# A change to a kernel

A Trainium2 kernel in raw Bass. Each change is traced through the code before it is run; then its result is given, and at the end why.

## The inputs

From the reference program:

~~~python
kernel_name = 'mk_cond_resid_d2_seqx_r4_6ac598'
_drawn_inputs = setup_inputs
def setup_inputs(seed: int=0):
    np.random.seed(seed)
    _w = jnp.asarray
    def _rec_inputs():
        import jax
        import jax.numpy as jnp
        _rk = jax.random.key(seed)
        x = 7.22e-05 + 1 * jax.random.normal(jax.random.fold_in(_rk, 1), (16, 256, 512), jnp.float32)
        _lenS = 256 - jax.random.randint(jax.random.fold_in(_rk, 7), (16,), 0, max(1, 256 // 4) + 1, jnp.int32)
        _lenS2 = 256 - jax.random.randint(jax.random.fold_in(_rk, 8), (16,), 0, max(1, 256 // 4) + 1, jnp.int32)
        cond_2048 = jax.random.bernoulli(jax.random.fold_in(_rk, 11), 0.5063, (16, 512)).astype(jnp.float32)
        return (x, cond_2048)
    x, cond_2048 = _rec_inputs()
    def _L0_cond_setup():
        import jax, jax.numpy as jnp
        import numpy as np
        NH = 8
        NEG = -1e+30
        key = jax.random.key(seed)
        k1, k2, k3, k4 = jax.random.split(key, 4)
        B, D, T = (4, 256, 512)
        x = jax.random.normal(k1, (B, D, T), dtype=jnp.float32)
        mask = jax.random.randint(k2, (B, T), 0, 2).astype(jnp.float32)
        lim = float(np.sqrt(6.0 / (D + D)))
        Wq = jax.random.uniform(k3, (D, D), dtype=jnp.float32, minval=-lim, maxval=lim)
        Wo = jax.random.uniform(k4, (D, D), dtype=jnp.float32, minval=-lim, maxval=lim)
        return {'x': x, 'mask': mask, 'Wq': Wq, 'Wo': Wo}
    _L0_cond_all = _L0_cond_setup()
    _L0_cond_in = {k: v for k, v in _L0_cond_all.items() if k in ('Wq', 'Wo')}
    del _L0_cond_all
    def _L1_cond_setup():
        import jax, jax.numpy as jnp
        import numpy as np
        B, T, D = (16, 128, 512)
        key = jax.random.key(seed)
        k0, k1, k2, k3 = jax.random.split(key, 4)
        scale = 1.0 / np.sqrt(D)
        return {'initial_state': jax.random.normal(k0, (B, D), jnp.float32), 'inputs': jax.random.normal(k1, (B, T, D), jnp.float32), 'W_ih': jax.random.normal(k2, (D, 3 * D), jnp.float32) * scale, 'W_hh': jax.random.normal(k3, (D, 3 * D), jnp.float32) * scale, 'b_ih': jnp.zeros((3 * D,), jnp.float32), 'b_hh': jnp.zeros((3 * D,), jnp.float32)}
    _L1_cond_all = _L1_cond_setup()
    _L1_cond_in = {k: v for k, v in _L1_cond_all.items() if k in ('W_ih', 'W_hh', 'b_ih', 'b_hh')}
    del _L1_cond_all
    return {'x': x, 'cond_2048': cond_2048, 'L0_cond_Wq': _L0_cond_in['Wq'], 'L0_cond_Wo': _L0_cond_in['Wo'], 'L1_cond_W_ih': _L1_cond_in['W_ih'], 'L1_cond_W_hh': _L1_cond_in['W_hh'], 'L1_cond_b_ih': _L1_cond_in['b_ih'], 'L1_cond_b_hh': _L1_cond_in['b_hh']}
def setup_inputs(seed=0):
    import zlib
    import numpy as np
    out = dict(_drawn_inputs(seed))
    spreads = {'L1_cond_b_ih': (0.0, 0.1), 'L1_cond_b_hh': (0.0, 0.1)}
    factors = {}
    for name, (base, spread) in spreads.items():
        noise = np.random.default_rng([zlib.crc32(name.encode()), seed]).standard_normal(out[name].shape)
        drawn = base * np.exp(spread * noise) if base else spread * noise
        out[name] = jnp.asarray(drawn.astype(out[name].dtype))
    for name, factor in factors.items():
        out[name] = (out[name] * factor).astype(out[name].dtype)
    return out
~~~

## The kernel

This version passes the check below. Lines that stand in the diff are not repeated here, as marked.

~~~python
from contextlib import ExitStack
import concourse.bass as bass
from concourse import mybir
F32 = mybir.dt.float32
BF16 = mybir.dt.bfloat16
ALU = mybir.AluOpType
ACT = mybir.ActivationFunctionType
AX = mybir.AxisListType
P = 128
B = 16
D = 256
T = 512
NH = 8
DK = D // NH
HG = P // DK
NG = NH // HG
GROUPS = B * NG
KT = T // P
TILES = KT * HG
# ... lines 20 to 25 stand in the diff
CHUNKS = D // CH
CB = CH * B
FILL = 7
EVAC = [3, 5, 7]
GATES = 3
STACKED = 16 * (12 + 2)
PLACED = 16 * 2
# ... lines 33 to 41 stand in the diff
        return ctx.enter_context(nc.psum_tensor(name, [P, 512], F32))
    def sem(name):
        return ctx.enter_context(nc.semaphore(name))
    wq = sb("wq", [P, NG, D])
    wo = sb("wo", [P, NG, D])
    x_proj = sb("x_proj", [P, NG, T])
    x_res = sb("x_res", [P, NG, T])
    mask_cols = sb("mask_cols", [P, T])
    mask_rows = sb("mask_rows", [B, T])
    live = sb("live", [B, T], BF16)
    dead = sb("dead", [B, T], BF16)
    q_all = sb("q_all", [P, T])
    q_live = sb("q_live", [P, T])
    q_rest = sb("q_rest", [P, T])
# ... lines 56 to 65 stand in the diff
    diag = sb("diag", [HG * KT, KT, P])
    max_rows = sb("max_rows", [HG * KT, KT, P])
    max_hi = sb("max_hi", [HG * KT, KT, P], BF16)
    max_lo = sb("max_lo", [HG * KT, KT, P], BF16)
    ones = sb("ones", [P, DK])
    sums = sb("sums", [P, T])
    raw = sb("raw", [P, T])
    inv_sum = sb("inv_sum", [P, T])
    context = [sb(f"context_{g}", [P, T]) for g in range(NG)]
    peek = [ps(f"peek_{i}") for i in range(2)]
    score = [ps(f"score_{i}") for i in range(2)]
    pv = ps("pv")
    psum_p = ps("psum_p")
    small = ps("small")
    final = ps("final")
    const_in, x_in, mask_in, xres_in = sem("const_in"), sem("x_in"), sem("mask_in"), sem("xres_in")
    mrow_in, live_made, dead_made, mrow_out = sem("mrow_in"), sem("live_made"), sem("dead_made"), sem("mrow_out")
    ones_made = sem("ones_made")
    q_done, q_copied, q_masked = sem("q_done"), sem("q_copied"), sem("q_masked")
    hi_made, rest_made, mid_made, lo_made, rest2_made = (sem("hi_made"), sem("rest_made"), sem("mid_made"),
                                                         sem("lo_made"), sem("rest2_made"))
    stacked = sem("stacked")
    v_turned, v_copied = sem("v_turned"), sem("v_copied")
    peek_done, peek_used = sem("peek_done"), sem("peek_used")
    max_turned, max_spread, maxhi_made, maxlo_made, max_in = (sem("max_turned"), sem("max_spread"),
                                                              sem("maxhi_made"), sem("maxlo_made"), sem("max_in"))
    score_done, probs_made = sem("score_done"), sem("probs_made")
    round_done, inv_made, context_made = sem("round_done"), sem("inv_made"), sem("context_made")
# ... lines 94 to 131 stand in the diff
                (q_mid, mid_made, ((keys1, 1), (qrys1, 2), (keys2, 1), (qrys2, 1))),
                (q_lo, lo_made, ((keys1, 3), (qrys2, 0))),
# ... lines 134 to 174 stand in the diff
        pool.wait_ge(live_made, 1)
# ... lines 176 to 230 stand in the diff
        dve.wait_ge(mrow_in, 16)
        dve.tensor_copy(live[:, :], mask_rows[:, :]).then_inc(live_made, 1)
# ... lines 233 to 390 stand in the diff
    cond = sb("cond", [P, P])
    xc = [sb(f"xc_{c}", [P, KF, CB]) for c in range(2)]
    gi = [sb(f"gi_{c}", [P, GATES, KF, CH, B]) for c in range(2)]
    sum_r, sum_n, sum_z = sb("sum_r", [P, P]), sb("sum_n", [P, P]), sb("sum_z", [P, P])
    cond_turned = sb("cond_turned", [P, P])
    r_pre, r_gate, hn, rhn, n_pre, n_gate, z_pre, z_gate, diff, zdiff = (
        sb(name, [P, KF, B]) for name in ("r_pre", "r_gate", "hn", "rhn", "n_pre", "n_gate",
                                          "z_pre", "z_gate", "diff", "zdiff"))
    y = sb("y", [P, KF, CB])
    y_rows = sb("y_rows", [P, T])
    rn = ps("rn")
# ... lines 402 to 407 stand in the diff
    xc_made, gi_summed, gi_made = sem("xc_made"), sem("gi_summed"), sem("gi_made")
    rn_done, z_done, r_turned, n_turned, z_turned = (
        sem("rn_done"), sem("z_done"), sem("r_turned"), sem("n_turned"), sem("z_turned"))
    rpre_made, hn_made, r_made, rhn_made, npre_made, n_made = (
        sem("rpre_made"), sem("hn_made"), sem("r_made"), sem("rhn_made"), sem("npre_made"), sem("n_made"))
    zpre_made, z_made, diff_made, zdiff_made = sem("zpre_made"), sem("z_made"), sem("diff_made"), sem("zdiff_made")
    y_made, y_done, y_copied, y_out = sem("y_made"), sem("y_done"), sem("y_copied"), sem("y_out")
    out_d = io["out"].rearrange("b t f -> t b f")
    block = ctx.enter_context(nc.Block())
    def chunked(eng, chunk):
        chunk(0, 0)
        chunk(1, 1)
        with eng.Fori(1, CHUNKS // 2 - 1) as pair:
            chunk(2 * pair, 0)
            chunk(2 * pair + 1, 1)
        chunk(CHUNKS - 2, 0)
        chunk(CHUNKS - 1, 1)
    def is_first(c):
        return isinstance(c, int) and c == 0
    def is_last(c):
        return isinstance(c, int) and c == CHUNKS - 1
    def batches(sums):
        return sums[:, :].rearrange("p (k b) -> p k b", k=KF)[:, :, 0:B]
    def old_state(side, s):
        if s:
            return state[side][:, :, s - 1, :]
# ... lines 434 to 439 stand in the diff
            sp.wait_ge(y_copied, c + 1)
            sp.dma_start(out_d[bass.ds(c * CH, CH), :, :], y_rows[:, :]).then_inc(y_out, 16)
        chunked(sp, chunk)
        sp.wait_ge(y_out, 16 * CHUNKS)
    @block.gpsimd
    def _(pool):
        pool.memset(cond[:, :], 0.0).then_inc(zeroed, 1)
        pool.wait_ge(zeroed, 1)
        for k in range(KF):
            pool.dma_start(cond[DK * k:DK * k + B, :],
                           io["mask"].rearrange("b (k j u) -> b k j u", k=KF, j=KF)[:, :, k, :]).then_inc(cond_in, 16)
        def fetch(c, side):
            pool.tensor_copy(xc[side][:, :, :].rearrange("p k (t b) -> p k t b", t=CH),
                             xT[:, :, bass.ds(c * CH, CH), :]).then_inc(xc_made, 1)
        fetch(0, 0)
        def chunk(c, side):
            if not is_last(c):
                wait(pool, gi_made, GATES * c)
                wait(pool, y_made, c)
                fetch(c + 1, 1 - side)
            pool.wait_ge(state_made, c * CH + CH + 1)
            pool.wait_ge(xc_made, c + 1)
            wait(pool, y_done, c)
            pool.tensor_tensor(y[:, :, :], state[side][:, :, :, :].rearrange("p k s b -> p k (s b)"),
                               xc[side][:, :, :], ALU.add).then_inc(y_made, 1)
        chunked(pool, chunk)
    @block.scalar
    def _(act):
        def copy_y(c):
            act.wait_ge(y_done, c + 1)
            wait(act, y_out, 16 * c)
            act.activation(y_rows[:, :], y_turned[:, :], ACT.Copy).then_inc(y_copied, 1)
        def chunk(c, side):
            for s in range(CH):
                t = c * CH + s
                act.wait_ge(rpre_made, t + 1)
                act.activation(r_gate[:, :, :], r_pre[:, :, :], ACT.Sigmoid).then_inc(r_made, 1)
                act.wait_ge(npre_made, t + 1)
                act.activation(n_gate[:, :, :], n_pre[:, :, :], ACT.Tanh).then_inc(n_made, 1)
                act.wait_ge(zpre_made, t + 1)
                act.activation(z_gate[:, :, :], z_pre[:, :, :], ACT.Sigmoid).then_inc(z_made, 1)
                if s == 2 and not is_first(c):
                    copy_y(c - 1)
        chunked(act, chunk)
        copy_y(CHUNKS - 1)
    @block.vector
    def _(dve):
        dve.memset(rn[:, :], 0.0).then_inc(psum_zeroed, 1)
        dve.memset(z[:, :], 0.0).then_inc(psum_zeroed, 1)
        dve.wait_ge(b_in, 32)
        dve.tensor_tensor(bias_i[:, 0:2 * KF], bias_i[:, 0:2 * KF], bias_h[:, 0:2 * KF],
                          ALU.add).then_inc(b_made, 1)
        dve.wait_ge(cond_in, 16 * KF)
        dve.transpose(cond_turned[:, :], cond[:, :]).then_inc(h0_turned, 1)
        dve.wait_ge(h0_turned, 1)
        dve.tensor_copy(state[1][:, :, CH - 1, :], batches(cond_turned)).then_inc(state_made, 1)
        dve.wait_ge(b_made, 1)
        def bias(vec, q, shape):
            return vec[:, KF * q:KF * q + KF].rearrange("p (k o) -> p k o", o=1).to_broadcast(shape)
        def gates(c, side, q):
            dve.wait_ge(gi_summed, GATES * c + q + 1)
            dve.tensor_tensor(gi[side][:, q, :, :, :].rearrange("p k s b -> p k (s b)"),
                              gi_sum[q][:, :].rearrange("p (k n) -> p k n", k=KF),
                              bias(bias_i, q, [P, KF, CB]), ALU.add).then_inc(gi_made, 1)
        for q in range(GATES):
            gates(0, 0, q)
        def chunk(c, side):
            for s in range(CH):
                t = c * CH + s
                if s == 0:
                    dve.wait_ge(gi_made, GATES * c + GATES)
                    if not isinstance(c, int) or c >= 2:
# ... lines 512 to 521 stand in the diff
                dve.wait_ge(hn_made, t + 1)
                dve.wait_ge(r_made, t + 1)
                dve.tensor_tensor(rhn[:, :, :], r_gate[:, :, :], hn[:, :, :], ALU.mult).then_inc(rhn_made, 1)
                dve.wait_ge(rhn_made, t + 1)
                dve.tensor_tensor(n_pre[:, :, :], rhn[:, :, :], gi[side][:, 2, :, s, :],
                                  ALU.add).then_inc(npre_made, 1)
                dve.wait_ge(z_done, t + 1)
                dve.transpose(sum_z[:, :], z[:, 0:P]).then_inc(z_turned, 1)
                dve.wait_ge(z_turned, t + 1)
                dve.tensor_tensor(z_pre[:, :, :], batches(sum_z), gi[side][:, 1, :, s, :],
                                  ALU.add).then_inc(zpre_made, 1)
                dve.wait_ge(n_made, t + 1)
                dve.tensor_tensor(diff[:, :, :], old_state(side, s), n_gate[:, :, :],
                                  ALU.subtract).then_inc(diff_made, 1)
                dve.wait_ge(diff_made, t + 1)
                dve.wait_ge(z_made, t + 1)
                dve.tensor_tensor(zdiff[:, :, :], z_gate[:, :, :], diff[:, :, :], ALU.mult).then_inc(zdiff_made, 1)
                dve.wait_ge(zdiff_made, t + 1)
                dve.tensor_tensor(state[side][:, :, s, :], n_gate[:, :, :], zdiff[:, :, :],
                                  ALU.add).then_inc(state_made, 1)
                if s in EVAC and not is_last(c):
                    gates(c + 1, 1 - side, EVAC.index(s))
# ... lines 544 to 550 stand in the diff
                q, m, k = f // (KF * KF), f // KF % KF, f % KF
                if f == 0:
                    pe.wait_ge(xc_made, c + 1)
                if m == 0 and k == 0:
                    wait(pe, gi_made, GATES * (c - 1) + q + 1)
                at = T * q + P * m
                mm = pe.matmul(gi_sum[q][:, P * m:P * m + P], wih[:, k, at:at + P], xc[side][:, k, :],
                               start=(k == 0), stop=(k == KF - 1))
                if m == KF - 1 and k == KF - 1:
                    mm.then_inc(gi_summed, 1)
        def turn_y(c):
            pe.wait_ge(y_made, c + 1)
            wait(pe, y_copied, c)
            for k in range(KF):
# ... lines 565 to 570 stand in the diff
                               whh[:, k, j, first:last], start=(k == 0), stop=(k == KF - 1))
            return mm
        def chunk(c, side):
            for s in range(CH):
                t = c * CH + s
                done = FILL * max(s - 1, 0)
                pe.wait_ge(state_made, t + 1)
                for k in range(KF):
                    mm = recur(rn, side, s, k, 0, 2 * P)
                mm.then_inc(rn_done, 1)
                for k in range(KF):
                    mm = recur(z, side, s, k, 2 * P, 3 * P)
                mm.then_inc(z_done, 1)
                if s == 1 and not is_first(c):
                    turn_y(c - 1)
                if s and not is_last(c):
                    gate_sums(c + 1, 1 - side, done, done + FILL)
        chunked(pe, chunk)
        turn_y(CHUNKS - 1)
def build(nc, io):
# ... lines 591 to 603 stand in the diff
    from concourse.bass_utils import run_bass_kernel_spmd
    w_hh = np.asarray(L1_cond_W_hh).reshape(T, GATES, KF, KF, DK)[:, [0, 2, 1]]
    arrays = {
        "x": x,
        "mask": cond_2048,
        "wq": np.asarray(L0_cond_Wq).T.reshape(D, NG, HG, DK).transpose(0, 1, 3, 2).reshape(D, D),
        "wo": np.asarray(L0_cond_Wo).T,
        "wih": L1_cond_W_ih,
        "whh": w_hh.transpose(0, 3, 1, 2, 4).reshape(T, GATES * T),
        "b_ih": np.asarray(L1_cond_b_ih).reshape(GATES * KF, P).T,
        "b_hh": np.asarray(L1_cond_b_hh).reshape(GATES * KF, P).T,
        "ident": np.eye(P, dtype=np.float32),
        "diag": -np.kron(np.eye(KT, dtype=np.float32), np.ones((HG, P), np.float32)),
    }
    arrays = {name: np.ascontiguousarray(a) for name, a in arrays.items()}
    nc = bacc.Bacc("TRN2", target_bir_lowering=False, num_devices=1)
    io = {name: nc.dram_tensor("in_" + name, a.shape, F32, kind="ExternalInput").ap() for name, a in arrays.items()}
    io["out"] = nc.dram_tensor("out_0", (B, D, T), F32, kind="ExternalOutput").ap()
    io["live"] = nc.dram_tensor("live_rows", (B, T), BF16, kind="Internal").ap()
    io["dead"] = nc.dram_tensor("dead_rows", (B, T), BF16, kind="Internal").ap()
    build(nc, io)
    result = run_bass_kernel_spmd(nc, [{"in_" + name: a for name, a in arrays.items()}], core_ids=[0])
    return result.results[0]["out_0"]
~~~

## The check

Each version is built for the chip and then run in the instruction-level simulator with its race detector on. The run must end, and the outputs must be finite and agree with the reference within bounds. A version can fail by a data race, a semaphore race, a deadlock, NaN or inf, wrong values, a read of memory that it has not written, or a refusal by the build. The simulator fills memory that was never written with NaN and refuses most reads of bytes that still belong to an earlier tile.

## Change 1, to the kernel above

~~~diff
--- before.py
+++ after.py
@@ -20,6 +20,8 @@
 BIG = 1e30
 SCALE = DK ** -0.5
 PASS2 = 2 * DK + 2 * KT + 1
+RING = 6
+PEEKS = [0, 5, 10, 16, 16]
 P_RING = 2
 KF = T // P
 CH = 8
@@ -33,9 +35,22 @@
 def wait(eng, sem, value):
     if not isinstance(value, int) or value > 0:
         eng.wait_ge(sem, value)
+class Group:
+    def __init__(self, turn, c):
+        self.turn, self.c = turn, c
+        self.n = c if isinstance(turn, int) else turn * RING + c
+        self.batch = c // NG if isinstance(turn, int) else turn * (RING // NG) + c // NG
+        self.half, self.third = c % NG, c % 3
+    @property
+    def exists(self):
+        return not isinstance(self.n, int) or 0 <= self.n < GROUPS
+    def shift(self, k):
+        return Group(self.turn, self.c + k)
+    def is_at(self, n):
+        return isinstance(self.n, int) and self.n == n
 def early(eng, value):
     return value if isinstance(value, int) else eng.compute_val(value)
-def attention(nc, ctx, io, xT, ident, whh, wih, w_in):
+def attention(nc, ctx, io, xT, ident, wih, w_in):
     def sb(name, shape, dt=F32):
         return ctx.enter_context(nc.sbuf_tensor(name, shape, dt))
     def ps(name):
@@ -56,10 +71,10 @@
     q_hi = sb("q_hi", [P, T], BF16)
     q_mid = sb("q_mid", [P, T], BF16)
     q_lo = sb("q_lo", [P, T], BF16)
-    keys1 = [sb(f"keys1_{p}", [P, HG, T], BF16) for p in range(2)]
-    qrys1 = [sb(f"qrys1_{p}", [P, HG, T], BF16) for p in range(2)]
-    keys2 = [sb(f"keys2_{p}", [P, HG, T], BF16) for p in range(2)]
-    qrys2 = [sb(f"qrys2_{p}", [P, HG, T], BF16) for p in range(2)]
+    keys1 = [sb(f"keys1_{p}", [P, HG, T], BF16) for p in range(3)]
+    qrys1 = [sb(f"qrys1_{p}", [P, HG, T], BF16) for p in range(3)]
+    keys2 = [sb(f"keys2_{p}", [P, HG, T], BF16) for p in range(3)]
+    qrys2 = [sb(f"qrys2_{p}", [P, HG, T], BF16) for p in range(3)]
     vals = [sb(f"vals_{p}", [P, KT, P]) for p in range(2)]
     probs = sb("probs", [P, P_RING, HG, T])
     row_max = sb("row_max", [P, HG * KT])
@@ -94,38 +109,28 @@
     sums_copied = sem("sums_copied")
     final_done, final_used = sem("final_done"), sem("final_used")
     x_d = io["x"].rearrange("b (g p) t -> b p g t", p=P)
-    def next_group(b, g, n=1):
-        return (b, g + n) if g + n < NG else (b + (g + n) // NG, (g + n) % NG)
-    def exists(b):
-        return not isinstance(b, int) or 0 <= b < B
-    def number(b, g):
-        return b * NG + g
     block = ctx.enter_context(nc.Block())
     def staged(eng, stage):
-        stage(-1, 0)
-        stage(-1, 1)
-        stage(0, 0)
-        stage(0, 1)
-        with eng.Fori(1, B - 1) as b:
-            for g in range(NG):
-                stage(b, g)
-        stage(B - 1, 0)
-        stage(B - 1, 1)
-        stage(B, 0)
+        for c in range(-2, RING):
+            stage(Group(0, c))
+        with eng.Fori(1, GROUPS // RING) as turn:
+            for c in range(RING):
+                stage(Group(turn, c))
+        for c in range(GROUPS // RING * RING, GROUPS + 2):
+            stage(Group(0, c))
+    def finished(G):
+        return G.shift(-NG) if G.half == NG - 1 else None
     @block.sync
     def _(sp):
         sp.dma_start(wq[:, :, :], io["wq"].rearrange("(g p) n -> p g n", p=P)).then_inc(const_in, 16)
-        sp.dma_start(wo[:, :, :], io["wo"].rearrange("(g p) n -> p g n", p=P)).then_inc(const_in, 16)
-        sp.dma_start(ident[:, :], io["ident"]).then_inc(const_in, 16)
-        sp.dma_start(diag[:, :, :], io["diag"].rearrange("r (a c) -> r a c", a=KT)).then_inc(const_in, 16)
-        def load_x(b):
-            wait(sp, q_done, number(b, 0))
-            sp.dma_start(x_proj[:, :, :], x_d[b]).then_inc(x_in, 16)
-            wait(sp, q_masked, number(b, 0))
-            sp.dma_start(mask_cols[:, :], io["mask"][bass.ds(b, 1), :].partition_broadcast(P)).then_inc(mask_in, 16)
-        def stack(b, g):
-            n = number(b, g)
-            made_at, read_at = early(sp, n + 1), early(sp, TILES * (n - 1))
+        def load_x(G):
+            wait(sp, q_done, G.n)
+            sp.dma_start(x_proj[:, :, :], x_d[G.batch]).then_inc(x_in, 16)
+            wait(sp, q_masked, G.n)
+            sp.dma_start(mask_cols[:, :],
+                         io["mask"][bass.ds(G.batch, 1), :].partition_broadcast(P)).then_inc(mask_in, 16)
+        def stack(G):
+            made_at, read_at = early(sp, G.n + 1), early(sp, TILES * (G.n - 2))
             wait(sp, score_done, read_at)
             for part, made, places in (
                 (q_hi, hi_made, ((keys1, 0), (qrys1, 0), (qrys1, 1), (keys1, 2), (qrys1, 3), (keys2, 0))),
@@ -134,41 +139,42 @@
             ):
                 sp.wait_ge(made, made_at)
                 for buffers, quarter in places:
-                    sp.dma_start(buffers[g][DK * quarter:DK * quarter + DK, :, :],
+                    sp.dma_start(buffers[G.third][DK * quarter:DK * quarter + DK, :, :],
                                  part[:, :]).then_inc(stacked, 16)
             at = 2 * DK + 2 * KT
             for buffers, row in ((keys2, "dead"), (qrys2, "live")):
-                sp.dma_start(buffers[g][at:at + 1, :, :],
-                             io[row][bass.ds(b, 1), :].rearrange("o (h t) -> o h t", h=1)
+                sp.dma_start(buffers[G.third][at:at + 1, :, :],
+                             io[row][bass.ds(G.batch, 1), :].rearrange("o (h t) -> o h t", h=1)
                              .to_broadcast([1, HG, T])).then_inc(stacked, 16)
-        def place_max(b, g):
-            n = number(b, g)
+        def place_max(G):
             for part, made, at in ((max_hi, maxhi_made, 2 * DK), (max_lo, maxlo_made, 2 * DK + KT)):
-                sp.wait_ge(made, n + 1)
-                sp.dma_start(qrys2[g][at:at + KT, :, :], part[:, :, :]).then_inc(max_in, 16)
-        def stage(b, g):
-            b1, g1 = next_group(b, g)
-            b2, g2 = next_group(b, g, 2)
-            if isinstance(b, int) and (b, g) == (0, 1):
+                sp.wait_ge(made, G.n + 1)
+                sp.dma_start(qrys2[G.third][at:at + KT, :, :], part[:, :, :]).then_inc(max_in, 16)
+        def stage(G):
+            after, projected = G.shift(1), G.shift(2)
+            if projected.exists and projected.half == 0:
+                load_x(projected)
+            if G.is_at(-2):
+                sp.dma_start(ident[:, :], io["ident"]).then_inc(const_in, 16)
+                sp.dma_start(diag[:, :, :], io["diag"].rearrange("r (a c) -> r a c", a=KT)).then_inc(const_in, 16)
+                sp.dma_start(wo[:, :, :], io["wo"].rearrange("(g p) n -> p g n", p=P)).then_inc(const_in, 16)
+                sp.wait_ge(mrow_out, 32)
+                sp.wait_ge(ones_made, 1 + len(keys2) + len(qrys2))
+            if G.is_at(2):
                 sp.dma_start(wih[:, :, :], io["wih"].rearrange("(k p) n -> p k n", p=P)).then_inc(w_in, 16)
-                sp.dma_start(whh[:, :, :, :],
-                             io["whh"].rearrange("(k p) (j n) -> p k j n", p=P, j=KF)).then_inc(w_in, 16)
-            if exists(b1):
-                stack(b1, g1)
-            if g2 == 0 and exists(b2):
-                load_x(b2)
-            if g == NG - 1 and exists(b):
-                wait(sp, final_done, 2 * b)
-                sp.dma_start(x_res[:, :, :], x_d[b]).then_inc(xres_in, 16)
-            if exists(b1):
-                place_max(b1, g1)
-        sp.wait_ge(mrow_out, 32)
-        sp.wait_ge(ones_made, 5)
+            if projected.exists:
+                stack(projected)
+            done = finished(G.shift(1))
+            if done and done.exists:
+                wait(sp, final_done, 2 * done.batch)
+                sp.dma_start(x_res[:, :, :], x_d[done.batch]).then_inc(xres_in, 16)
+            if after.exists:
+                place_max(after)
         staged(sp, stage)
     @block.gpsimd
     def _(pool):
         for buf in (*keys2, *qrys2):
-            pool.memset(buf[2 * DK:PASS2 + 23, :, :], 1.0).then_inc(ones_made, 1)
+            pool.memset(buf[2 * DK:3 * DK, :, :], 1.0).then_inc(ones_made, 1)
         pool.wait_ge(ones_made, len(keys2) + len(qrys2))
         pool.memset(ones[:, :], 1.0).then_inc(ones_made, 1)
         pool.dma_start(mask_rows[:, :], io["mask"]).then_inc(mrow_in, 16)
@@ -176,55 +182,51 @@
         pool.dma_start(io["live"], live[:, :]).then_inc(mrow_out, 16)
         pool.wait_ge(dead_made, 2)
         pool.dma_start(io["dead"], dead[:, :]).then_inc(mrow_out, 16)
-        def stage(b, g):
-            b2, g2 = next_group(b, g, 2)
-            if not exists(b2):
-                return
-            n = number(b2, g2)
-            pool.wait_ge(mid_made, n + 1)
-            wait(pool, stacked, STACKED * n)
-            pool.tensor_tensor(q_lo[:, :], q_rest[:, :], q_mid[:, :], ALU.subtract).then_inc(lo_made, 1)
+        def stage(G):
+            projected = G.shift(2)
+            if projected.exists:
+                pool.wait_ge(mid_made, projected.n + 1)
+                wait(pool, stacked, STACKED * projected.n)
+                pool.tensor_tensor(q_lo[:, :], q_rest[:, :], q_mid[:, :], ALU.subtract).then_inc(lo_made, 1)
         staged(pool, stage)
     @block.scalar
     def _(act):
-        def project(b, g):
-            n = number(b, g)
-            act.wait_ge(q_masked, n + 1)
-            wait(act, v_turned, n)
+        def project(G):
+            act.wait_ge(q_masked, G.n + 1)
+            wait(act, v_turned, G.n)
             act.activation(q_all[:, :], small[:, :], ACT.Copy).then_inc(q_copied, 1)
-            wait(act, stacked, STACKED * n)
-            act.activation(q_hi[:, :], q_live[:, :], ACT.Copy).then_inc(hi_made, 1)
-            act.wait_ge(rest_made, n + 1)
-            act.activation(q_mid[:, :], q_rest[:, :], ACT.Copy).then_inc(mid_made, 1)
-        def values(b, g):
-            n = number(b, g)
-            act.wait_ge(v_turned, n + 1)
-            wait(act, round_done, KT * (n - 1))
-            act.activation(vals[g][:, :, :].rearrange("p a c -> p (a c)"), small[:, :],
+        def values(G):
+            act.wait_ge(v_turned, G.n + 1)
+            wait(act, round_done, KT * (G.n - 1))
+            act.activation(vals[G.half][:, :, :].rearrange("p a c -> p (a c)"), small[:, :],
                            ACT.Copy).then_inc(v_copied, 1)
-        def finish(b):
-            for half in range(2):
-                act.wait_ge(final_done, 2 * b + half + 1)
-                act.activation(xT[:, 2 * half:2 * half + 2, :, bass.ds(b, 1)].rearrange("p k t o -> p k (t o)"),
-                               final[:, :].rearrange("p (k t) -> p k t", k=2), ACT.Copy).then_inc(final_used, 1)
-        def stage(b, g):
-            b1, g1 = next_group(b, g)
-            b2, g2 = next_group(b, g, 2)
-            n = number(b, g)
+        def finish(batch, half):
+            act.wait_ge(final_done, 2 * batch + half + 1)
+            act.activation(xT[:, 2 * half:2 * half + 2, :, bass.ds(batch, 1)].rearrange("p k t o -> p k (t o)"),
+                           final[:, :].rearrange("p (k t) -> p k t", k=2), ACT.Copy).then_inc(final_used, 1)
+        def stage(G):
+            after, projected, done = G.shift(1), G.shift(2), finished(G)
             for i in range(KT):
-                if exists(b):
+                if G.exists:
                     for h in range(HG):
-                        act.wait_ge(score_done, TILES * n + HG * i + h + 1)
-                        if h == 0 and (not isinstance(b, int) or KT * n + i >= P_RING):
-                            act.wait_ge(round_done, KT * n + i - P_RING + 1)
+                        act.wait_ge(score_done, TILES * G.n + HG * i + h + 1)
+                        if h == 0:
+                            wait(act, round_done, KT * G.n + i - P_RING + 1)
                         act.activation(probs[:, i % P_RING, h, :], score[h % 2][:, :], ACT.Exp,
                                        scale=SCALE).then_inc(probs_made, 1)
-                if i == 1 and exists(b1):
-                    values(b1, g1)
-                if i == 2 and g == 0 and exists(b - 1):
-                    finish(b - 1)
-            if exists(b2):
-                project(b2, g2)
+                        if i == 1 and h == 0 and after.exists:
+                            values(after)
+                        if i == 2 and h == 0 and projected.exists:
+                            project(projected)
+                        if i >= 2 and h == 2 and done and done.exists:
+                            finish(done.batch, i - 2)
+                else:
+                    if i == 1 and after.exists:
+                        values(after)
+                    if i == 2 and projected.exists:
+                        project(projected)
+                    if i >= 2 and done and done.exists:
+                        finish(done.batch, i - 2)
         staged(act, stage)
     @block.vector
     def _(dve):
@@ -233,158 +235,160 @@
         dve.tensor_scalar(mask_rows[:, :], mask_rows[:, :], -1.0, None, ALU.add).then_inc(dead_made, 1)
         dve.wait_ge(dead_made, 1)
         dve.tensor_scalar(dead[:, :], mask_rows[:, :], BIG, None, ALU.mult).then_inc(dead_made, 1)
-        def project(b, g):
-            n = number(b, g)
+        def project(G):
+            n = G.n
+            dve.wait_ge(mask_in, 16 * (G.batch + 1))
             dve.wait_ge(q_done, n + 1)
-            dve.wait_ge(mask_in, 16 * (b + 1))
-            wait(dve, hi_made, n)
             dve.tensor_tensor(q_live[:, :], small[:, :], mask_cols[:, :], ALU.mult).then_inc(q_masked, 1)
+            wait(dve, stacked, STACKED * n)
+            dve.wait_ge(q_masked, n + 1)
+            dve.tensor_copy(q_hi[:, :], q_live[:, :]).then_inc(hi_made, 1)
+            wait(dve, lo_made, n)
             dve.wait_ge(hi_made, n + 1)
-            dve.wait_ge(q_masked, n + 1)
-            wait(dve, lo_made, n)
             dve.tensor_tensor(q_rest[:, :], q_live[:, :], q_hi[:, :], ALU.subtract).then_inc(rest_made, 1)
-        def maxima(b, g):
-            n = number(b, g)
-            wait(dve, max_turned, n)
-            for i in range(KT):
-                for h in range(HG):
-                    dve.wait_ge(peek_done, TILES * n + HG * i + h + 1)
-                    dve.tensor_reduce(row_max[:, HG * i + h:HG * i + h + 1], peek[h % 2][:, :], AX.X,
-                                      ALU.max).then_inc(peek_used, 1)
-        def spread(b, g):
-            n = number(b, g)
+            dve.wait_ge(rest_made, n + 1)
+            dve.tensor_copy(q_mid[:, :], q_rest[:, :]).then_inc(mid_made, 1)
+        def maxima(G, first, last):
+            if first == 0:
+                wait(dve, max_turned, G.n)
+            for s in range(first, last):
+                dve.wait_ge(peek_done, TILES * G.n + s + 1)
+                dve.tensor_reduce(row_max[:, s:s + 1], peek[s % 2][:, :], AX.X, ALU.max).then_inc(peek_used, 1)
+        def spread(G):
+            n = G.n
             dve.wait_ge(max_turned, n + 1)
             turned = small[0:HG * KT, 0:P].rearrange("r (o c) -> r o c", o=1).to_broadcast([HG * KT, KT, P])
             dve.tensor_tensor(max_rows[:, :, :], turned, diag[:, :, :], ALU.mult).then_inc(max_spread, 1)
+            wait(dve, max_in, PLACED * n)
             dve.wait_ge(max_spread, n + 1)
-            wait(dve, max_in, PLACED * n)
             dve.tensor_copy(max_hi[:, :, :], max_rows[:, :, :]).then_inc(maxhi_made, 1)
             dve.wait_ge(maxhi_made, n + 1)
             dve.tensor_tensor(max_lo[:, :, :], max_rows[:, :, :], max_hi[:, :, :],
                               ALU.subtract).then_inc(maxlo_made, 1)
-        def normalise(b, g):
-            n = number(b, g)
-            dve.wait_ge(round_done, KT * (n + 1))
+        def take_sums(G):
+            wait(dve, context_made, G.n)
+            dve.wait_ge(round_done, KT * (G.n + 1))
             dve.tensor_copy(sums[:, :], psum_p[:, :]).then_inc(sums_copied, 1)
-            wait(dve, context_made, n)
             dve.tensor_copy(raw[:, :], pv[:, :]).then_inc(sums_copied, 1)
-            dve.wait_ge(sums_copied, 2 * n + 2)
+        def normalise(G):
+            dve.wait_ge(sums_copied, 2 * G.n + 2)
             dve.reciprocal(inv_sum[:, :], sums[:, :]).then_inc(inv_made, 1)
-            dve.wait_ge(inv_made, n + 1)
-            if not isinstance(b, int) or b >= 1:
-                dve.wait_ge(final_done, 2 * b)
-            dve.tensor_tensor(context[g][:, :], raw[:, :], inv_sum[:, :], ALU.mult).then_inc(context_made, 1)
-        def stage(b, g):
-            b0, g0 = (b, g - 1) if g else (b - 1, NG - 1)
-            b1, g1 = next_group(b, g)
-            b2, g2 = next_group(b, g, 2)
-            if exists(b0):
-                normalise(b0, g0)
-            if exists(b1):
-                maxima(b1, g1)
-                spread(b1, g1)
-            if exists(b2):
-                project(b2, g2)
+            wait(dve, final_done, 2 * G.batch)
+            dve.wait_ge(inv_made, G.n + 1)
+            dve.tensor_tensor(context[G.half][:, :], raw[:, :], inv_sum[:, :], ALU.mult).then_inc(context_made, 1)
+        def stage(G):
+            before, after, projected = G.shift(-1), G.shift(1), G.shift(2)
+            for i in range(KT):
+                if after.exists:
+                    maxima(after, PEEKS[i], PEEKS[i + 1])
+                if i == 0 and before.exists:
+                    take_sums(before)
+                if i == 1 and projected.exists:
+                    project(projected)
+            if after.exists:
+                spread(after)
+            if before.exists:
+                normalise(before)
         dve.wait_ge(const_in, 64)
         staged(dve, stage)
     @block.tensor
     def _(pe):
         pe.wait_ge(const_in, 64)
-        pe.wait_ge(ones_made, 5)
-        def project(b, g):
-            n = number(b, g)
-            pe.wait_ge(x_in, 16 * (b + 1))
-            wait(pe, max_spread, n)
+        pe.wait_ge(ones_made, 1 + len(keys2) + len(qrys2))
+        def project(G):
+            pe.wait_ge(x_in, 16 * (G.batch + 1))
+            wait(pe, v_copied, G.n)
             for k in range(NG):
-                mm = pe.matmul(small[:, :], wq[:, k, P * g:P * g + P], x_proj[:, k, :],
+                mm = pe.matmul(small[:, :], wq[:, k, P * G.half:P * G.half + P], x_proj[:, k, :],
                                start=(k == 0), stop=(k == NG - 1))
             mm.then_inc(q_done, 1)
-        def peeks(b, g, i):
-            n = number(b, g)
-            if i == 0:
-                pe.wait_ge(stacked, STACKED * (n + 1))
-            for h in range(HG):
-                wait(pe, peek_used, TILES * n + HG * i + h - 1)
-                pe.matmul(peek[h % 2][:, :], keys1[g][:, h, P * i:P * i + P], qrys1[g][:, h, :],
+        def peeks(G, first, last):
+            if first == 0:
+                pe.wait_ge(stacked, STACKED * (G.n + 1))
+            for s in range(first, last):
+                i, h = s // HG, s % HG
+                wait(pe, peek_used, TILES * G.n + s - 1)
+                pe.matmul(peek[s % 2][:, :], keys1[G.third][:, h, P * i:P * i + P], qrys1[G.third][:, h, :],
                           start=True, stop=True).then_inc(peek_done, 1)
-        def turn_max(b, g):
-            n = number(b, g)
-            pe.wait_ge(peek_used, TILES * (n + 1))
-            pe.wait_ge(v_copied, n + 1)
+        def turn_max(G):
+            pe.wait_ge(peek_used, TILES * (G.n + 1))
+            n2 = min(G.n + 2, GROUPS) if isinstance(G.n, int) else G.n + 2
+            pe.wait_ge(q_copied, n2)
             pe.transpose(small[0:HG * KT, 0:P], row_max[:, :], ident[:, :]).then_inc(max_turned, 1)
-        def turn_values(b, g):
-            n = number(b, g)
-            pe.wait_ge(q_copied, n + 1)
+        def turn_values(G):
+            pe.wait_ge(q_copied, G.n + 1)
+            wait(pe, max_spread, G.n)
             for a in range(KT):
                 mm = pe.transpose(small[:, P * a:P * a + P], q_all[:, P * a:P * a + P], ident[:, :])
             mm.then_inc(v_turned, 1)
-        def scores(b, g, i):
-            n = number(b, g)
+        def score_tile(G, i, h):
+            wait(pe, probs_made, TILES * G.n + HG * i + h - 1)
+            pe.matmul(score[h % 2][:, :], keys1[G.third][:, h, P * i:P * i + P], qrys1[G.third][:, h, :],
+                      start=True, stop=False)
+            if i == 0 and h == 0:
+                pe.wait_ge(max_in, PLACED * (G.n + 1))
+            pe.matmul(score[h % 2][:, :], keys2[G.third][0:PASS2, h, P * i:P * i + P],
+                      qrys2[G.third][0:PASS2, h, :], start=False, stop=True).then_inc(score_done, 1)
+        def weigh(G, i):
+            if i == 0:
+                wait(pe, sums_copied, 2 * G.n)
+                pe.wait_ge(v_copied, G.n + 1)
+            pe.wait_ge(probs_made, TILES * G.n + HG * (i + 1))
             for h in range(HG):
-                wait(pe, probs_made, TILES * n + HG * i + h - 1)
-                pe.matmul(score[h % 2][:, :], keys1[g][:, h, P * i:P * i + P], qrys1[g][:, h, :],
-                          start=True, stop=False)
-                if i == 0 and h == 0:
-                    pe.wait_ge(max_in, PLACED * (n + 1))
-                pe.matmul(score[h % 2][:, :], keys2[g][0:PASS2, h, P * i:P * i + P], qrys2[g][0:PASS2, h, :],
-                          start=False, stop=True).then_inc(score_done, 1)
-        def weigh(b, g, i):
-            n = number(b, g)
-            if i == 0:
-                wait(pe, sums_copied, 2 * n)
-                pe.wait_ge(v_copied, n + 1)
-            pe.wait_ge(probs_made, TILES * n + HG * (i + 1))
-            for h in range(HG):
-                pe.matmul(pv[DK * h:DK * h + DK, :], vals[g][:, i, h:P:HG], probs[:, i % P_RING, h, :],
+                pe.matmul(pv[DK * h:DK * h + DK, :], vals[G.half][:, i, h:P:HG], probs[:, i % P_RING, h, :],
                           start=(i == 0), stop=(i == KT - 1))
             for h in range(HG):
                 mm = pe.matmul(psum_p[DK * h:DK * h + DK, :], ones[:, :], probs[:, i % P_RING, h, :],
                                start=(i == 0), stop=(i == KT - 1))
             mm.then_inc(round_done, 1)
-        def finish(b):
-            pe.wait_ge(context_made, NG * (b + 1))
-            pe.wait_ge(xres_in, 16 * (b + 1))
-            for half in range(2):
-                wait(pe, final_used, 2 * b + half)
-                for kk in range(2):
-                    k = 2 * half + kk
-                    at = D * kk
-                    for g in range(NG):
-                        pe.matmul(final[:, at + P * g:at + P * g + P], x_res[:, g, P * k:P * k + P], ident[:, :],
-                                  start=(kk == 0 and g == 0), stop=False, is_transpose=True, skip_group_check=True)
-                    for g in range(NG):
-                        mm = pe.matmul(final[:, at:at + D], context[g][:, P * k:P * k + P], wo[:, g, :],
-                                       start=False, stop=(g == NG - 1), skip_group_check=True)
-                mm.then_inc(final_done, 1)
-        def stage(b, g):
-            b0, g0 = (b, g - 1) if g else (b - 1, NG - 1)
-            b1, g1 = next_group(b, g)
-            b2, g2 = next_group(b, g, 2)
+        def finish(G, half):
+            if half == 0:
+                pe.wait_ge(xres_in, 16 * (G.batch + 1))
+                pe.wait_ge(context_made, G.n + 1)
+            wait(pe, final_used, 2 * G.batch + half)
+            for kk in range(2):
+                k = 2 * half + kk
+                at = D * kk
+                for g in range(NG):
+                    pe.matmul(final[:, at + P * g:at + P * g + P], x_res[:, g, P * k:P * k + P], ident[:, :],
+                              start=(kk == 0 and g == 0), stop=False, is_transpose=True, skip_group_check=True)
+                for g in range(NG):
+                    mm = pe.matmul(final[:, at:at + D], context[g][:, P * k:P * k + P],
+                                   wo[:, g, :], start=False, stop=(g == NG - 1), skip_group_check=True)
+            mm.then_inc(final_done, 1)
+        def stage(G):
+            before, after, projected, done = G.shift(-1), G.shift(1), G.shift(2), finished(G)
             for i in range(KT):
-                if exists(b):
-                    scores(b, g, i)
-                if i == 0 and exists(b0):
-                    weigh(b0, g0, KT - 1)
-                if i >= 1 and exists(b):
-                    weigh(b, g, i - 1)
-                if exists(b1):
-                    peeks(b1, g1, i)
-                if i == 0 and exists(b1):
-                    turn_values(b1, g1)
-                if i == 2 and g == 0 and exists(b0):
-                    finish(b0)
-            if exists(b1):
-                turn_max(b1, g1)
-            if exists(b2):
-                project(b2, g2)
+                at = PEEKS[i]
+                for h in range(HG):
+                    if G.exists:
+                        score_tile(G, i, h)
+                    more = PEEKS[i] + (PEEKS[i + 1] - PEEKS[i]) * (h + 1) // HG
+                    if after.exists:
+                        peeks(after, at, more)
+                    at = more
+                if i == 0 and after.exists:
+                    turn_values(after)
+                if i == 0 and before.exists:
+                    weigh(before, KT - 1)
+                if i == 1 and projected.exists:
+                    project(projected)
+                if i >= 1 and G.exists:
+                    weigh(G, i - 1)
+                if i == 2:
+                    if after.exists:
+                        turn_max(after)
+                if i in (1, 2) and done and done.exists:
+                    finish(done, i - 1)
         staged(pe, stage)
-def gru(nc, ctx, io, xT, ident, whh, wih, w_in):
+def gru(nc, ctx, io, xT, ident, wih, w_in):
     def sb(name, shape, dt=F32):
         return ctx.enter_context(nc.sbuf_tensor(name, shape, dt))
     def ps(name):
         return ctx.enter_context(nc.psum_tensor(name, [P, 512], F32))
     def sem(name):
         return ctx.enter_context(nc.semaphore(name))
+    whh = sb("whh", [P, KF, KF, GATES * P])
     bias_i = sb("bias_i", [P, GATES * KF])
     bias_h = sb("bias_h", [P, GATES * KF])
     state = [sb(f"state_{c}", [P, KF, CH, B]) for c in range(2)]
@@ -402,6 +406,7 @@
     z = ps("z")
     gi_sum = [ps(f"gi_sum_{q}") for q in range(GATES)]
     y_turned = ps("y_turned")
+    whh_in = sem("whh_in")
     b_in, cond_in, b_made, zeroed, psum_zeroed = (sem("b_in"), sem("cond_in"), sem("b_made"), sem("zeroed"),
                                                   sem("psum_zeroed"))
     h0_turned, state_made = sem("h0_turned"), sem("state_made")
@@ -434,6 +439,8 @@
         return state[1 - side][:, :, CH - 1, :]
     @block.sync
     def _(sp):
+        sp.dma_start(whh[:, :, :, :],
+                     io["whh"].rearrange("(k p) (j n) -> p k j n", p=P, j=KF)).then_inc(whh_in, 16)
         sp.dma_start(bias_i[:, :], io["b_ih"]).then_inc(b_in, 16)
         sp.dma_start(bias_h[:, :], io["b_hh"]).then_inc(b_in, 16)
         def chunk(c, side):
@@ -512,10 +519,10 @@
                         dve.wait_ge(y_made, c - 1)
                 dve.wait_ge(rn_done, t + 1)
                 dve.transpose(sum_r[:, :], rn[:, 0:P]).then_inc(r_turned, 1)
+                dve.transpose(sum_n[:, :], rn[:, P:2 * P]).then_inc(n_turned, 1)
                 dve.wait_ge(r_turned, t + 1)
                 dve.tensor_tensor(r_pre[:, :, :], batches(sum_r), gi[side][:, 0, :, s, :],
                                   ALU.add).then_inc(rpre_made, 1)
-                dve.transpose(sum_n[:, :], rn[:, P:2 * P]).then_inc(n_turned, 1)
                 dve.wait_ge(n_turned, t + 1)
                 dve.tensor_tensor(hn[:, :, :], batches(sum_n), bias(bias_h, 2, [P, KF, B]),
                                   ALU.add).then_inc(hn_made, 1)
@@ -544,7 +551,7 @@
         chunked(dve, chunk)
     @block.tensor
     def _(pe):
-        pe.wait_ge(w_in, 32)
+        pe.wait_ge(w_in, 16)
         pe.wait_ge(psum_zeroed, 2)
         def gate_sums(c, side, first, last):
             for f in range(first, min(last, GATES * KF * KF)):
@@ -565,6 +572,7 @@
                 mm = pe.transpose(y_turned[:, P * k:P * k + P], y[:, k, :], ident[:, :])
             mm.then_inc(y_done, 1)
         gate_sums(0, 0, 0, GATES * KF * KF)
+        pe.wait_ge(whh_in, 16)
         def recur(sums, side, s, k, first, last):
             for j in range(KF):
                 mm = pe.matmul(sums[DK * j:DK * j + B, 0:last - first], old_state(side, s)[:, k, :],
@@ -591,13 +599,12 @@
     with ExitStack() as ctx:
         xT = ctx.enter_context(nc.sbuf_tensor("xT", [P, KF, D, B], F32))
         ident = ctx.enter_context(nc.sbuf_tensor("ident", [P, P], F32))
-        whh = ctx.enter_context(nc.sbuf_tensor("whh", [P, KF, KF, GATES * P], F32))
         wih = ctx.enter_context(nc.sbuf_tensor("wih", [P, KF, GATES * T], F32))
         w_in = ctx.enter_context(nc.semaphore("w_in"))
         with ExitStack() as inner:
-            attention(nc, inner, io, xT, ident, whh, wih, w_in)
+            attention(nc, inner, io, xT, ident, wih, w_in)
         with ExitStack() as inner:
-            gru(nc, inner, io, xT, ident, whh, wih, w_in)
+            gru(nc, inner, io, xT, ident, wih, w_in)
 def kernel(x, cond_2048, L0_cond_Wq, L0_cond_Wo, L1_cond_W_ih, L1_cond_W_hh, L1_cond_b_ih, L1_cond_b_hh):
     import numpy as np
     import concourse.bacc as bacc
~~~

### Trace

1. Hunks, in order.
- `RING = 6` and `PEEKS` are added; class `Group` gives n, batch, half and third.
- keys1, qrys1, keys2 and qrys2 go from two to three buffers.
- `staged` runs c = -2..5, then turns 1..4 of six, then c = 30..33.
- SP: the order of constants, the `mrow_out`/`ones_made` waits, `stack` two groups ahead, `place_max`, x_res and wih.
- Pool: memset of rows 64..95, and q_lo.
- ScalarE: no longer makes q_hi and q_mid; `values`, `project` and `finish` move inside the exp loop.
- VectorE: makes q_hi and q_mid; maxima are split, `take_sums` leaves `normalise`, and `spread` reorders its waits.
- PE: score tiles interleave with peeks; `project`, `turn_max` and `finish` move; new waits guard `small`.
- GRU: whh becomes local with `whh_in`, `w_in` drops to 16, and the sum_n transpose moves earlier.

2. Loop coverage. `Fori(1, 5)` gives n = 6..29 and the static tail 30..33. For turn 1, c = 0: n = 6, batch 3, third 0. `shift(-1)` has c = -1: n = 5, batch 3 + (-1) = 2, half 1, third 2. Group 5 static gives the same. For turn 4, c = 5, shift(2): n = 31, batch 12 + 3 = 15, half 1, third 1 = 31 % 3. `exists` is always true in the loop; the largest index there is 31 and the smallest n is 4, so nothing is out of range. The indices agree.

3. Space. Outer: xT 65536 + ident 512 + wih 24576 = 90624 bytes. Attention: twelve stacked buffers of 4096 make 49152; probs 16384; the remaining listed buffers come to about 48 KiB. The total is about 204500 bytes, against about 208 KiB usable by the Trainium skill's SBUF page. The gap is above 5 KiB. In the GRU whh replaces freed attention buffers. PSUM stays at eight tensors and eight banks.

4. Start-up. `keys2` and `qrys2` give six memsets, then `ones` makes `ones_made` 7; SP and PE wait for `1 + len(keys2) + len(qrys2)` = 7. Rows 64..95 cover PASS2 = 73, and rows 0..63 come from `stack`. Could SP block while VectorE waits `const_in` 64? SP issues all four constant loads before waiting `mrow_out` 32, and VectorE makes live and dead before its own wait. No cycle.

5. The three-way ring. `stack(n)` waits `score_done` for TILES*(n-2), so groups up to n-3 are scored, and n-3 has the same third. Peeks of n-3 were issued before those scores, and PE matmuls complete in order. For n = 3 the wait is 16: group 0. `place_max(n)` follows `stack(n)` on SP, so the same guard holds. Closed.

6. Query parts. q_live, then `q_masked`; q_hi waits `stacked` 224*n and `q_masked` n+1; q_rest waits `lo_made` n and `hi_made` n+1; q_mid waits `rest_made` n+1. Does q_mid overwrite a part that a DMA still reads? The `stacked` wait earlier on VectorE covers all 14 transfers of n-1. q_lo waits it too. No DMA of group n starts before `hi_made` n+1, so intermediate counts of two groups cannot mix in `stacked`. Rewriting q_live is safe, since VectorE already waited `rest_made` n before q_mid of n-1.

7. Bank `small`, stage G. `turn_values(G+1)` waits `q_copied` G+2 (q_all is filled; that copy waited `q_masked`) and `max_spread` G+1 (spread of G is done). `project(G+2)` waits `v_copied` G+2. `turn_max(G+1)` waits `q_copied` min(G+3, 32). Does turn_max destroy q of G+2 before use? Both readers have finished by that `q_copied`, and `turn_values` later reads q_all. At G = 30, n2 = min(33, 32) = 32, which group 31's copy reaches; without the cap it would hang. q_all is rewritten after `v_turned` n. No two engines meet in this bank.

8. Peeks and maxima. i = 0 covers 0..4 in cuts 1, 2, 3, 5; i = 1 covers 5..9; i = 2 covers 10..15; i = 3 none. Peek s waits `peek_used` 16n+s-1, so the reader of s-2 is done; at s = 0 that is 16n-1, the previous group's tile 14. Bank s%2 matches on both sides. `row_max` is rewritten only after `max_turned` n.

9. Possible cycle in stage G, middle trip G = 7. VectorE's `take_sums(6)` needs `round_done` 28, from `weigh(6, 3)` at PE i = 0; the peeks ahead of it, 0..4, need reads only to s = 2, which VectorE does first. PE `project(9)` needs `v_copied` 9: ScalarE does `values(8)` after exp (1,0), whose `round_done` 28 is already issued. PE tile (1,3) needs exp (1,1), just after `values`, which needs `v_turned` from i = 0. `turn_max(8)` needs ScalarE's `project(9)` after exp (2,0); this needs `round_done` 29 from `weigh(7, 0)`, issued at i = 1, and `q_masked` from VectorE i = 1, which waits only SP's stage-6 stack. `weigh(7, 0)` needs `sums_copied` 14, from `take_sums(6)`. All edges point backward.

10. Finish at G = 7: done = 5, batch 2. SP loaded x_res in stage 6 after `final_done` 4. `context_made` 6 came at the end of VectorE's stage 6. Half 1 at PE i = 2 waits `final_used` 5, from ScalarE after exp (2,2); tile (2,2) was already issued, and ScalarE's wait `final_done` 5 was met at i = 1. ScalarE's second copy at (3,2) needs `final_done` 6, issued at i = 2. VectorE's `normalise(6)` waits `final_done` 6 after `spread(8)`; neither finish half waits on it. Closed.

11. SP against PE: SP in stage G does `stack(G+2)`, then x_res, then `place_max(G+1)`, whose sources need only PE work of stage G up to i = 2. Score (0,0) of G+1 then waits `max_in`. In `spread` the `max_in` wait still precedes the max_hi write. No cycle.

12. sums, raw and inv_sum: `take_sums(n)` waits `context_made` n, so the earlier readers are done; pv and psum_p restart only after `sums_copied` 2n. vals[half] is rewritten after `round_done` 4(n-1), so group n-2 is weighed. probs slot i%2 waits 4n+i-1, the correct count.

13. Tail: stage 32 does `weigh(31, 3)`, `take_sums(31)`, `normalise(31)` and the x_res load of batch 15 (`final_done` 30). Stage 33 does both finish halves; ScalarE's `else` branch copies them. xT is complete.

14. GRU. PE waits `w_in` 16 for wih, one transfer, and `whh_in` 16 before `recur`. The whh load follows the attention block, like the bias loads. Its reused bytes have no DMA left pending: stacks, max rows, x and x_res were all awaited. sum_n's previous reader completed by `hn_made` t; hn waits `n_turned`; PE rewrites rn only after `state_made`, later than both transposes. Sound.

15. Weighing. No fault was found. The riskiest access is `turn_max` writing `small` while the next projection sits there; `pe.wait_ge(q_copied, n2)` closes it, with `max_spread` guarding the next write. A residual risk lies in builder behaviour with the larger loop body. The forecast is a pass.

Verdict before the run: it passes the check (chance of passing: 90 in 100).

### Result

The version passed the check.

## Why change 1 passed

A near version failed with a data race:

~~~text
RaceCondition: Single-core race (core 0)
WRITE(context_0) without proper synchronization with prior op READ(context_0) which is PE instruction #368, but this WRITE is only synchronized with PE instructions through #349.
Prior Instruction I-3261 :  PE Matmult out=[dt.float32@final_set:[[512, 128], [1, 256]]] in=[dt.float32@wo_set:[[512, 128], [1, 256]], dt.float32@context_0_set:[[512, 128], [1, 128]]] start_tensor_calc=False stop_tensor_calc=False tile_size=(128, 128) tile_position=(0, 0) 
[cut]
~~~

From that version to this one (the hunks that bear on the fault; 5 others are left out):

~~~diff
--- before.py
+++ after.py
@@ -273,5 +274,5 @@
             dve.wait_ge(sums_copied, 2 * G.n + 2)
             dve.reciprocal(inv_sum[:, :], sums[:, :]).then_inc(inv_made, 1)
-            wait(dve, final_done, 2 * (G.batch - 1))
+            wait(dve, final_done, 2 * G.batch)
             dve.wait_ge(inv_made, G.n + 1)
             dve.tensor_tensor(context[G.half][:, :], raw[:, :], inv_sum[:, :], ALU.mult).then_inc(context_made, 1)
~~~

`context` has only two buffers, indexed `G.half`, so group 6 (batch 3, half 0) writes the buffer group 4 filled for batch 2. PE's `finish(5)` reads both `context[g]` in stage 7, and VectorE's `normalise(6)` runs at the end of that same stage. The line that keeps this right is `wait(dve, final_done, 2 * G.batch)`. `finish` gives two increments per batch, so value 6 means both halves of batches 0 to 2 are done.

The near version had `wait(dve, final_done, 2 * (G.batch - 1))`. For batch 3 that is 4, which covers batches 0 and 1 only. Its message names this pair: a WRITE of context_0 against PE instruction #368, a `Matmult` reading `wo_set` and `context_0_set` into `final_set`, while the write is synchronized only through #349. That is the second matmul form of `finish`. The batch at fault is not named. For this write of `context_0`, `inv_made`, `sums_copied` and `round_done` order nothing after `finish`.

The rule, that a buffer may be rewritten by another engine only after its last reader is awaited, follows from the code and the message. The kernel before the change held it with `dve.wait_ge(final_done, 2 * b)`. Splitting `finish` into halves at i = 1 and 2 adds no cycle: `final_done` 6 does not depend on `normalise(6)`.

On a chip. No chip run of this version is shown, and a pass in the simulator leaves that open.

The trace in hindsight. The forecast was right. Step 10 decided most: it gave `final_done` 6 for `normalise(6)`, but tested that wait only for a cycle. It did not ask what the wait protects in `context`, and step 15 named `small` as the riskiest place instead.

Step 2 is false in "the smallest n is 4": `before` at turn 1, c = 0 and `finished` at c = 1 both give n = 5.

Step 9 is false in "which waits only SP's stage-6 stack": `q_masked` for group 9 first waits `mask_in` 80 and `q_done` 10. The `stacked` wait, 2016, comes after that increment. Both waits are still met, so the conclusion stands.

The pass settles step 15's doubt about the larger loop body, for the build and the simulator only.

To carry over. When work on a double-buffered tile is moved or split across pipeline stages, recount for each rewrite which semaphore value proves that the previous batch's last reader finished, and test that wait for the race as well as for a cycle.
